# A change to a kernel

A Trainium2 kernel in raw Bass for eight cores. Each change is traced through the code before it is run; then its result is given, and at the end why.

## The inputs

From the reference program:

~~~python
kernel_name = 'mk_flamingo_gated_d1_seqx_r2_7ab65c'
~~~

The reference program's inputs, by name, type and shape, before any split over the cores:

~~~text
x: float32 [4, 1024, 512]
ctx_1024: float32 [4, 2048, 512]
mask_BxS2_ik0: int32 [4, 2048]
g_xattn: float32 [1]
g_ffn: float32 [1]
L0_xattn_Wq: float32 [512, 512]
L0_xattn_bq: float32 [512]
L0_xattn_Wk: float32 [512, 512]
L0_xattn_bk: float32 [512]
L0_xattn_Wv: float32 [512, 512]
L0_xattn_bv: float32 [512]
L0_ffn_m1: float32 [512, 64]
L0_ffn_m2: float32 [64, 32, 64]
L0_ffn_mb: float32 [32, 64]
L0_ffn_w1: float32 [512, 32, 64]
L0_ffn_w2: float32 [64, 32, 512]
L0_ffn_b2: float32 [512]
~~~

## The kernel

This version passes the check below. Parts that the changes do not touch are left out, as marked.

~~~python
from collections import namedtuple
from contextlib import ExitStack
from math import prod
import concourse.bass as bass
from concourse import mybir
F32 = mybir.dt.float32
F16 = mybir.dt.float16
I32 = mybir.dt.int32
ACT = mybir.ActivationFunctionType
ALU = mybir.AluOpType
AX_X = mybir.AxisListType.X
P = 128
B, SQ, SKV, D, H = 4, 1024, 2048, 512, 16
# ... lines 14 to 19 left out
DFF = D1 * D2
# ... lines 21 to 23 left out
N = 512
BANKS = 8
HG = P // W
GROUPS = H // HG
CC = SKV // N
JT = SKV // P
ST = N // P
# ... lines 31 to 33 left out
ITEMS = HG * ST * CC
assert N * CORES == B * SQ
# ... lines 36 to 43 left out
for _g in range(2, GROUPS):
    _next = [item for c in range(CC) for item in chunk_items(_g, c)]
    LATER += _next[:LEAD] + [("turn", _g - 1)] + _next[LEAD:]
LATER += [("turn", GROUPS - 1)]
# ... lines 48 to 58 left out
AT_W = {"k": 24576, "v": 32768, "q": 40960}
AT_SPILL, AT_PAIR_H, AT_PAIR_L = 49152, 57344, 65536
AT_OUT_H, AT_MASK, AT_ONES = 73728, 86016, 90112
AT_PROBS = {(0, 0): AT_STAGE[1], (0, 1): AT_W["k"], (1, 0): AT_W["v"], (1, 1): AT_PAIR_H}
AT_SUMS = (AT_PAIR_L, AT_OUT_H)
def norm_statistics(dve, n, moments, stats, small, step):
# ... lines 65 to 69 left out
    dve.tensor_tensor(gap, stats[:, :, 1], stats[:, :, 4], ALU.subtract)
    dve.tensor_tensor(tmp, stats[:, :, 2], stats[:, :, 5], ALU.add).then_inc(step, 1)
    dve.wait_ge(step, base + 2)
    dve.tensor_scalar(mean, total, 0.5, None, ALU.mult)
    dve.tensor_tensor(inv, gap, gap, ALU.mult)
    dve.tensor_scalar(rstd, tmp, 1.0 / D, EPS, ALU.mult, ALU.add).then_inc(step, 1)
    dve.wait_ge(step, base + 3)
    dve.scalar_tensor_tensor(var_eps, inv, 0.25, rstd, ALU.mult, ALU.add).then_inc(step, 1)
def norm_scale(dve, n, small, sqrt_done, step, unit=1.0):
# ... lines 79 to 83 left out
    dve.tensor_tensor(tmp, inv, inv, ALU.mult).then_inc(step, 1)
    dve.wait_ge(step, base + 6)
    dve.tensor_tensor(rstd, tmp, var_eps, ALU.mult).then_inc(step, 1)
    dve.wait_ge(step, base + 7)
    dve.tensor_scalar(tmp, rstd, -0.5 * unit, 1.5 * unit, ALU.mult, ALU.add).then_inc(step, 1)
    dve.wait_ge(step, base + 8)
    dve.tensor_tensor(rstd, inv, tmp, ALU.mult).then_inc(step, 1)
# ... lines 91 to 100 left out
def project(nc, ctx, arena, ident, banks, x, ctxT, mask, WqT, WkT, WvT, bq, bk, stacks, V, maxima, neg_max, shift, shift_loaded, w1, w2,
            w_spilled, spill_stored, g_attn, g_ffn, gate):
    K, Q = stacks
# ... lines 104 to 110 left out
    STEPS = [("K", 0, m) for m in range(GROUPS)] + [("T", 0, k) for k in range(KT)]
    STEPS += [("Q", 0, m) for m in range(GROUPS)] + [("V", 0, s) for s in range(ST)]
    for kind, c in (("K", 1), ("V", 1), ("K", 2), ("K", 3), ("V", 2), ("V", 3)):
        STEPS += [(kind, c, at) for at in range(ST)]
    assert GROUPS == ST and CC == 4
# ... lines 116 to 122 left out
    _first = number("K", 1, 1)
# ... lines 124 to 130 left out
    def sb(name, shape, dt):
        return ctx.enter_context(nc.sbuf_tensor(name, shape, dt))
    def sem(name):
        return ctx.enter_context(nc.semaphore("p_" + name))
    stage = [carve(arena, AT_STAGE[i], (KT, N), F32) for i in range(STAGES)]
    w_pair = {n: carve(arena, AT_W[n], (2, KT, D), F16) for n in "kvq"}
    w_h, w_l = ({n: w_pair[n][:, i] for n in "kvq"} for i in range(2))
    pair_h = carve(arena, AT_PAIR_H, (2, KT, N), F16)
    pair_l = carve(arena, AT_PAIR_L, (2, KT, N), F16)
    out_h = carve(arena, AT_OUT_H, (3, GROUPS, N), F16)
    out_l = V[:, 3 * ST:, :].rearrange("p j d -> p (j d)").bitcast(F16).rearrange("p (i g n) -> p i g n", i=2, g=GROUPS)
# ... lines 142 to 146 left out
    ones_h = carve(arena, AT_ONES, (N,), F16)[0:H * CC]
# ... lines 148 to 182 left out
    ROW_DMAS = 2 + GROUPS
# ... lines 184 to 209 left out
    def sync(sp):
        srcs = {"k": WkT, "v": WvT, "q": WqT}
        def load(name, halves=range(2)):
            n = load_of[name]
            for half in halves:
# ... lines 215 to 217 left out
                elif name[0] == "c":
                    c = int(name[1])
                    src = ctxT[half * HALF * P:(half + 1) * HALF * P, c * N:(c + 1) * N].rearrange(
# ... lines 221 to 224 left out
        def store(out, kind, c):
            sp.wait_ge(lo_done, LOS[number(kind, c, GROUPS - 1)] + 1)
            hi, lo = out_h[:, hi_buffer(kind, c)], out_l[:, lo_buffer(kind, c)[0]]
            low_at, high_at = (LO, (HI0, HI1)) if kind == "K" else (HI1, (HI0, LO))
            def rows(at, src, stored):
                for h in range(HG):
                    to = out[at:at + W, h, c] if kind == "K" else out[at:at + W, :, h, :]
# ... lines 232 to 246 left out
        for n, g in enumerate((g_attn, g_ffn)):
            sp.dma_start(gate[:, 0, n:n + 1], g.partition_broadcast(P)).then_inc(gates_loaded, 16)
        sp.wait_ge(bank_filled, number("T", 0, KT - 1) + 1)
        load("c1")
        store(K, "K", 0)
# ... lines 252 to 257 left out
        sp.dma_start(K[ONE_ROW:ONE_ROW + 1].rearrange("o h c g t -> o (h c g t)"), ones_h[:]).then_inc(rows_stored, 16)
        sp.dma_start(Q[MASK_ROW:MASK_ROW + 1].rearrange("o g h t -> o (g h t)"), ones_h[0:H, :]).then_inc(rows_stored, 16)
        sp.wait_ge(spread_ready, 1)
        for g in range(GROUPS):
            sp.dma_start(K[MASK_ROW:MASK_ROW + 1, :, :, g, :], mask_b[0:HG, :]).then_inc(rows_stored, 16)
        for c in range(1, CC):
            store(K, "K", c)
        sp.wait_ge(turn_left, 1)
        sp.dma_start(Q[ONE_ROW:ONE_ROW + 1, 0].rearrange("o h t -> o (h t)"), shift[:, 0, :]).then_inc(shift_loaded, 16)
    def gpsimd(pool):
# ... lines 268 to 273 left out
        def split_lo_of(name):
            for half in range(2):
                pool.wait_ge(split_hi, hi_number(name, half) + 1)
                pool.tensor_tensor(part(split_to(name, pair_l, w_l), half), part(source(name), half),
                                   part(split_to(name, pair_h, w_h), half), ALU.subtract
# ... lines 279 to 287 left out
        def spill_split(n):
            pool.wait_ge(spill_hi, n + 1)
            to = spill_out(n)
            pool.tensor_tensor(to[:, 1], spill_place(n), to[:, 0], ALU.subtract).then_inc(spill_lo, 1)
# ... lines 292 to 307 left out
    def scalar(act):
        def split(name, halves=range(2)):
            if name == "c1":
                act.wait_ge(bank_filled, number("Q", 0, GROUPS - 1) + 1)
            elif name == "c2":
                act.wait_ge(bank_filled, number("V", 0, ST - 1) + 1)
            elif name == "c3":
                act.wait_ge(bank_filled, number("V", 1, ST - 1) + 1)
            for half in halves:
                wait_loaded(act, name, half)
                act.activation(part(split_to(name, pair_h, w_h), half), part(source(name), half), ACT.Copy
                               ).then_inc(split_hi, 1)
        def leave(n):
            kind, c, at = STEPS[n]
            bank = bank_of(n)
            if kind == "K" and c >= 2 and at == 0:
                act.wait_ge(high_stored[f"K{c - 2}"], HIGHS)
            if kind == "K" and c >= 2:
                act.wait_ge(set_filled, 2 * (sets_of(c - 2)[-1] + 1))
            act.wait_ge(bank_filled, n + 1)
            if kind == "V":
# ... lines 329 to 333 left out
                act.activation(V[:, c * ST + at, :], bank, ACT.Copy).then_inc(values_out, 1)
                return
            if kind == "K":
                ins = act.activation(out_h[:, hi_buffer(kind, c), at, :], bank, ACT.Identity, bias=bk_f[:, at:at + 1])
            elif kind == "Q":
                if at == 0:
                    act.wait_ge(bias_ready, 1)
                ins = act.activation(out_h[:, hi_buffer(kind, c), at, :], bank, ACT.Identity, bias=bq_s[:, at:at + 1])
            else:
                ins = act.activation(pair_h[:, PAIR["x"], at, :], bank, ACT.Copy)
            ins.then_inc(hi_done, 1)
        def spill_hi_of(n):
            act.wait_ge(spill_loaded[n % SPILL_RING], 16 * (n // SPILL_RING + 1))
            if n >= OUT_RING:
                act.wait_ge(spill_stored[n % OUT_RING], 16 * (n // OUT_RING))
            act.activation(spill_out(n)[:, 0], spill_place(n), ACT.Copy).then_inc(spill_hi, 1)
        act.wait_ge(ident_ready, 1)
        act.activation(warm[:], ident[:, 0:1], ACT.Sqrt)
        for half in range(2):
# ... lines 353 to 362 stand in the diff
                split("c1")
            if (kind, c, at) == ("V", 0, ST - 1):
                split("c2")
            if (kind, c, at) == ("V", 1, ST - 1):
                split("c3")
            if (kind, c, at) == ("K", 2, 0):
                act.wait_ge(gates_loaded, 16 * 2)
                act.activation(gate[:, 1, :], gate[:, 0, :], ACT.Tanh)
            if n in SPILL_STEPS:
                spill_hi_of(SPILL_STEPS.index(n))
    def vector(dve):
        def weight_lo(name, halves=range(2)):
            for half in halves:
                dve.wait_ge(split_hi, hi_number(name, half) + 1)
                dve.tensor_tensor(part(split_to(name, pair_l, w_l), half), part(source(name), half),
                                  part(split_to(name, pair_h, w_h), half), ALU.subtract).then_inc(split_lo[name], 1)
        def leave(n):
# ... lines 380 to 383 left out
            if kind in "KQ" and at == 0:
                before = lo_buffer(kind, c)[1]
                if before is not None:
                    dve.wait_ge(before, LOWS)
            dve.wait_ge(hi_done, LOS[n] + 1)
            if kind == "T":
                ins = dve.tensor_tensor(pair_l[:, PAIR["x"], at, :], bank, pair_h[:, PAIR["x"], at, :], ALU.subtract)
            else:
                bias = bk_f if kind == "K" else bq_s
                ins = dve.scalar_tensor_tensor(out_l[:, lo_buffer(kind, c)[0], at, :], bank, bias[:, at:at + 1],
                                               out_h[:, hi_buffer(kind, c), at, :], ALU.add, ALU.subtract)
            ins.then_inc(lo_done, 1)
        def maximum(i, h):
# ... lines 397 to 400 left out
            dve.tensor_tensor_reduce(out=bank, in0=bank, in1=mask_b[:, c * N:(c + 1) * N], scale=1.0, scalar=LOWEST,
# ... lines 402 to 411 left out
        def norm_rows():
# ... lines 413 to 420 left out
            for s in range(ST):
                last = dve.tensor_scalar(rows[:, s, :], rows[:, s, :], moments[:, 2, s:s + 1], small[:, 4, s:s + 1],
                                         ALU.subtract, ALU.mult)
# ... lines 424 to 429 left out
        dve.tensor_scalar(bq_s[:], bq_f[:], SCALE, None, ALU.mult).then_inc(bias_ready, 1)
        for n, (kind, c, at) in enumerate(STEPS):
            if n > 0:
                leave(n - 1)
            if (kind, at) == ("Q", 1):
                dve.wait_ge(spread_loaded, 16)
                dve.tensor_scalar(mask_b[:], mask_spread, MASKED, -MASKED, ALU.mult, ALU.add).then_inc(spread_ready, 1)
# ... lines 437 to 446 left out
    def tensor(pe):
        def weight(name, cols):
            return lambda k: (w_h[name][:, k, cols], w_l[name][:, k, cols])
        def moving(name, cols=slice(0, N)):
            return lambda k: (pair_h[:, PAIR[name], k, cols], pair_l[:, PAIR[name], k, cols])
# ... lines 452 to 456 left out
        def step(n):
            kind, c, at = STEPS[n]
            bank = bank_of(n)
            cols = slice(at * P, (at + 1) * P)
            if kind == "T":
# ... lines 462 to 464 left out
                for s in range(ST):
                    last = pe.transpose(bank[:, s * P:(s + 1) * P], source("x")[:, s, cols], ident[:])
# ... lines 467 to 471 left out
            left, right = {"K": (weight("k", cols), moving(f"c{c}")),
                           "V": (moving(f"c{c}", cols), weight("v", slice(0, D)))}[kind]
            for k in range(KT):
                if kind == "K" and at == 0 and k % HALF == 0:
# ... lines 476 to 483 left out
        def queries():
            def products(w, lo, last):
                for m in range(GROUPS):
                    n = number("Q", 0, m)
                    cols = slice(m * P, (m + 1) * P)
                    if w is w_h and not lo:
                        pe.wait_ge(lo_done, LOS[number("K", 0, m)] + 1)
                    for k in range(KT):
# ... lines 492 to 494 left out
                        ins = pe.matmul(bank_of(n), w["q"][:, k, cols], x[:, PAIR["x"], k, :],
# ... lines 496 to 503 left out
        def first_keys():
            groups = [slice(m * P, (m + 1) * P) for m in range(GROUPS)]
            def products(w, pair, half, start=False):
                for m, cols in enumerate(groups):
                    for k in range(half * HALF, (half + 1) * HALF):
                        pe.matmul(banks[:, m, :], w["k"][:, k, cols], pair[:, PAIR["c0"], k, :],
# ... lines 510 to 518 left out
            for m, cols in enumerate(groups):
                pair_product(pe, banks[:, m, :], weight("k", cols), moving("c0"), range(HALF, KT), start=False
                             ).then_inc(bank_filled, 1)
        def maxima_set(i):
            c, g, s = SETS[i]
            pe.wait_ge(hi_done, LOS[number("K", c, g)] + 1)
# ... lines 525 to 528 left out
            for h in range(HG):
# ... lines 530 to 533 left out
                rows = slice(h * W, (h + 1) * W)
                last = pe.matmul(banks[:, RING + h, :], out_h[rows, hi_buffer("Q", 0), g, s * P:(s + 1) * P],
                                 out_h[rows, hi_buffer("K", c), g, :], start=True, stop=True)
# ... lines 537 to 548 left out
    return Stage(sync, gpsimd, scalar, vector, tensor, {
        "bank_filled": bank_filled, "steps": len(STEPS), "values_out": values_out, "set_free": set_free,
        "rows_stored": rows_stored, "rows": 16 * ROW_DMAS, "high_stored": high_stored, "highs": HIGHS,
        "low_stored": low_stored, "lows": LOWS, "c3_split": split_lo["c3"]})
def attend(nc, ctx, arena, before, ident, banks, x, bv, stacks, V, maxima, neg_max, shift, shift_loaded, w_spilled, spill_stored,
           x_f, heads, den, gate, w1_h, w1_l, w2_h, w2_l, m1, m2, mb, m1_f, m1_h, m1_l, m2_f, m2_1, m2_2, m1_ready, m2_ready, bias_ready):
    K, Q = stacks
    PAIRS = JT // 2
    UNITS = GROUPS * PAIRS
    QUADS = UNITS // 2
    QUADS_OF = PAIRS // 2
    SCORES = 2 * HG
    SCORE_RING, SLOT_RING, SUM_BANK, O_BANK, DEN_BANK = 3, 2, 5, 6, 7
    SLOT_BANK = SCORE_RING
    LAST_RING = SCORE_RING + 1
    LAST_SCORE = SCORES * PAIRS * (GROUPS - 1)
    assert LAST_SCORE % SCORE_RING == 0
    SPREAD = PAIRS * (GROUPS - 1) - 1
    EVEN = len(LATER) - 1
    items_of = [list(range(EVEN * u // SPREAD, EVEN * (u + 1) // SPREAD)) if u < SPREAD else [] for u in range(UNITS)]
# ... lines 569 to 571 left out
    ZERO_AT, HI_AT = UNITS - 7, UNITS - 4
# ... lines 573 to 577 left out
    def sums_before(quad):
        return 3 * quad - (quad == QUADS)
    def pool_heads(g):
        return HG - 1 if g < GROUPS - 1 else HG // 2
    def sum_banks(g):
        return banks[:, SUM_BANK + 1 - (HG - pool_heads(g)):SUM_BANK + 1, :]
    def sb(name, shape, dt):
        return ctx.enter_context(nc.sbuf_tensor(name, shape, dt))
    def sem(name):
        return ctx.enter_context(nc.semaphore("a_" + name))
    probs = {at: carve(arena, AT_PROBS[at], (HG, N), F32) for at in AT_PROBS}
    quad_sum = [carve(arena, at, (HG, N), F32) for at in AT_SUMS]
    selector = carve(arena, AT_ONES, (GROUPS, W), F32)
# ... lines 591 to 611 left out
    exp_done = sem("exp_done")
# ... lines 613 to 616 left out
    den_done = sem("den_done")
    den_copied = sem("den_copied")
    o_copied = sem("o_copied")
# ... lines 620 to 622 left out
    def sync(sp):
# ... lines 624 to 626 left out
        def load_weight(to, part, w, groups_done):
            if groups_done > 0:
                sp.wait_ge(exp_done, SCORES * PAIRS * groups_done)
            pieces, _, _, cols = w_spilled.shape
            to = to.rearrange("p k (m f) c -> p (k m) f c", f=cols // N)
            for f in range(cols // N):
                src = w_spilled[w * pieces // 2:(w + 1) * pieces // 2, :, part, f * N:(f + 1) * N]
                sp.dma_start(to[:, :, f, :], src.rearrange("n p c -> p n c")).then_inc(w_loaded, 16)
        sp.dma_start(mb_f[:], mb.rearrange("o (p c) -> (o p) c", p=P)).then_inc(mb_loaded, 16)
        sp.wait_ge(before["rows_stored"], before["rows"])
        sp.wait_ge(before["set_free"], HG * len(SETS))
        for name in ("Q0", "K3"):
            sp.wait_ge(before["high_stored"][name], before["highs"])
# ... lines 640 to 643 left out
        for at in (0, DL):
# ... lines 645 to 651 left out
        sp.wait_ge(exp_done, SCORES * PAIRS * (GROUPS - 1))
        for at in (0, DL):
# ... lines 654 to 656 left out
        for i, at in enumerate((BIAS_HI, BIAS_LO)):
# ... lines 658 to 661 left out
    def gpsimd(pool):
        pool.wait_ge(before["bank_filled"], before["steps"])
        pool.wait_ge(before["set_free"], HG * len(SETS))
        for name in ("K2", "K3"):
            pool.wait_ge(before["high_stored"][name], before["highs"])
        for quad in range(QUADS):
            total, own = quad_sum[quad % 2], pool_heads(quad // QUADS_OF)
            if quad >= 2:
                pool.wait_ge(den_done, quad - 1)
            pool.wait_ge(exp_done, SCORES * (2 * quad + 1))
            pool.tensor_tensor(total[:, 0:own], probs[0, 0][:, 0:own], probs[0, 1][:, 0:own], ALU.add
                               ).then_inc(pool_summed, 1)
            pool.wait_ge(exp_done, SCORES * (2 * quad + 1) + HG)
            pool.wait_ge(pool_summed, 3 * quad + 1)
            pool.tensor_tensor(total[:, 0:own], total[:, 0:own], probs[1, 0][:, 0:own], ALU.add
                               ).then_inc(pool_summed, 1)
            if quad < QUADS - 1:
                pool.wait_ge(exp_done, SCORES * (2 * quad + 2))
                pool.wait_ge(pool_summed, 3 * quad + 2)
                pool.tensor_tensor(total[:, 0:own], total[:, 0:own], probs[1, 1][:, 0:own], ALU.add
                                   ).then_inc(pool_summed, 1)
            if quad == RESIDUAL_AT[0] - 1:
                pool.wait_ge(bv_loaded, 16)
                pool.tensor_scalar(bv_f[:], bv_f[:], gate[:, 1, 0:1], None, ALU.mult).then_inc(bv_scaled, 1)
            if quad in RESIDUAL_AT:
                pool.wait_ge(x_loaded, 16)
                pool.wait_ge(bv_scaled, 1)
                rows = x_f[:, RESIDUAL_AT.index(quad), :]
                pool.tensor_tensor(rows, rows, bv_f[:], ALU.add)
            if quad == M1_AT[1]:
                pool.wait_ge(m1_hi, 1)
                pool.tensor_tensor(m1_l[:], m1_f[:], m1_h[:], ALU.subtract).then_inc(m1_ready, 1)
        pool.wait_ge(exp_done, SCORES * UNITS)
        pool.wait_ge(pool_summed, 3 * QUADS - 1)
        pool.wait_ge(m2_loaded, 16 * 2)
        pool.wait_ge(m2_hi, 1)
        rows = slice(DL, 2 * DL)
# ... lines 699 to 707 stand in the diff
            for q in range(SCORES):
                jj, h = divmod(q, HG)
                if h == 0 and u >= 2:
                    act.wait_ge(pv_done, 2 * (u - 2) + jj + 1)
                    act.wait_ge(pool_summed, 3 * (quad - 1) + (2 + jj if u % 2 else 1))
                    act.wait_ge(dve_summed, 2 * (u - 2) + jj + 1)
                act.wait_ge(scores_ready, SCORES * u + q + 1)
                act.activation(probs[u % 2, jj][:, h, :], banks[:, score_bank(SCORES * u + q), :], ACT.Exp
                               ).then_inc(exp_done, 1)
            if u == PAIRS:
                for stored in spill_stored:
                    act.wait_ge(stored, 16 * w_spilled.shape[0] // len(spill_stored))
            if u % PAIRS == 0 and u > 0:
                copy_o(u // PAIRS - 1)
            if u == 0:
                act.wait_ge(mb_loaded, 16)
                act.activation(mb_h[:, 0, :], mb_f[:], ACT.Copy).then_inc(mb_hi, 1)
            if u == M1_AT[0]:
                act.wait_ge(m1_loaded, 16 * 2)
                act.activation(m1_h[:], m1_f[:], ACT.Copy).then_inc(m1_hi, 1)
# ... lines 728 to 736 stand in the diff
            bank = banks[:, SLOT_BANK + n % SLOT_RING, :]
            dve.wait_ge(slot_filled, n + 1)
            if kind == "turn":
                dve.tensor_copy(shift[:, g, :], bank[0:HG * ST, 0:P]).then_inc(slot_free, 1)
                return
            _, _, c, h, s = LATER[n]
            column = item_column(h, s, c)
            dve.tensor_reduce(maxima[:, g, column:column + 1], bank, AX_X, ALU.max).then_inc(slot_free, 1)
            if LATER[n] == chunk_items(g, CC - 1)[-1]:
                dve.wait_ge(slot_free, n + 1)
                dve.tensor_reduce(neg_max[:, 0:HG * ST], maxima[:, g, :].rearrange("p (r c) -> p r c", c=CC),
                                  AX_X, ALU.max, negate=True).then_inc(neg_max_ready, 1)
        def add(u, jj):
            g, p = divmod(u, PAIRS)
            total, terms = sum_banks(g), probs[u % 2, jj][:, pool_heads(g):HG, :]
            dve.wait_ge(exp_done, SCORES * u + HG * (jj + 1))
# ... lines 753 to 759 left out
        def copy_sum(g):
            dve.wait_ge(dve_summed, 2 * PAIRS * (g + 1) - (g == GROUPS - 1))
            if g > 0:
                dve.wait_ge(den_done, QUADS_OF * g)
            dve.tensor_copy(quad_sum[g % 2][:, pool_heads(g):HG, :], sum_banks(g)).then_inc(sum_copied, 1)
        dve.wait_ge(before["rows_stored"], before["rows"])
        dve.memset(selector[:], 0.0).then_inc(zeros_ready, 1)
        dve.wait_ge(zeros_ready, 1)
        for g in range(GROUPS):
            dve.memset(selector[:, g, g:g + 1], 1.0).then_inc(selector_ready, 1)
        for u in range(UNITS):
# ... lines 771 to 780 left out
            if u == ZERO_AT:
                dve.wait_ge(exp_done, SCORES * PAIRS * (GROUPS - 1))
                dve.memset(m2_2[0:DL, :], 0.0).then_inc(m2_zeros, 1)
                dve.wait_ge(mb_hi, 1)
                dve.tensor_tensor(mb_h[:, 1, :], mb_f[:], mb_h[:, 0, :], ALU.subtract).then_inc(mb_lo, 1)
# ... lines 786 to 788 left out
        add(UNITS - 1, 0)
        copy_sum(GROUPS - 1)
    def tensor(pe):
        def stacked(name):
            pe.wait_ge(before["high_stored"][name], before["highs"])
            pe.wait_ge(before["low_stored"][name], before["lows"])
        def slot(n):
# ... lines 796 to 799 left out
            elif n == 0:
                pe.wait_ge(before["values_out"], JT)
                pe.wait_ge(before["set_free"], HG * (len(SETS) - 1) + 1)
# ... lines 803 to 808 left out
            pe.matmul(bank, Q[0:ONE_ROW, g, h, s * P:(s + 1) * P], K[0:ONE_ROW, h, c, g, :],
                      start=True, stop=True).then_inc(slot_filled, 1)
        def scores(u, q):
            g, p = divmod(u, PAIRS)
            jj, h = divmod(q, HG)
            j, n = 2 * p + jj, SCORES * u + q
            if n == 0:
                pe.wait_ge(before["rows_stored"], before["rows"])
                stacked("Q0")
            if g == 0 and q == 0 and j % ST == 0:
                stacked(f"K{j // ST}")
            if p == 0 and q == 0:
                pe.wait_ge(shift_loaded, 16 * (g + 1))
            if n < SCORE_RING:
                pe.wait_ge(before["values_out"], JT - ST + n + 1)
            if n >= LAST_SCORE + LAST_RING:
                pe.wait_ge(exp_done, n - LAST_RING + 1)
            elif n >= LAST_SCORE + SCORE_RING:
                pe.wait_ge(slot_free, len(LATER))
            elif n >= SCORE_RING:
                pe.wait_ge(exp_done, n - SCORE_RING + 1)
            pe.matmul(banks[:, score_bank(n), :], K[0:ROWS, h, j // ST, g, j % ST * P:(j % ST + 1) * P], Q[0:ROWS, g, h, :],
                      start=True, stop=True).then_inc(scores_ready, 1)
        def values(u, jj):
            g, p = divmod(u, PAIRS)
            pe.wait_ge(exp_done, SCORES * u + HG * (jj + 1))
            if u == 0 and jj == 0:
                pe.wait_ge(before["values_out"], JT)
                pe.wait_ge(before["set_free"], HG * len(SETS))
            if p == 0 and jj == 0 and g > 0:
                pe.wait_ge(o_copied, g)
            for h in range(HG):
                last = pe.matmul(banks[h * W:(h + 1) * W, O_BANK, :], V[:, 2 * p + jj, g * P + h * W:g * P + (h + 1) * W],
                                 probs[u % 2, jj][:, h, :], start=(p == 0 and jj == 0), stop=(p == PAIRS - 1 and jj == 1))
            last.then_inc(pv_done, 1)
        def sum_keys(g, terms, heads_of, start, stop):
            for h in heads_of:
                last = pe.matmul(banks[h * W:(h + 1) * W, DEN_BANK, :], selector[:, g, :], terms[:, h, :],
                                 start=start, stop=stop)
            return last
        def denominators(quad):
            g = quad // QUADS_OF
            if quad == 0:
                pe.wait_ge(selector_ready, GROUPS)
            pe.wait_ge(pool_summed, sums_before(quad + 1))
            last = sum_keys(g, quad_sum[quad % 2], range(pool_heads(g)), quad == 0, False)
            if quad % QUADS_OF == QUADS_OF - 1:
                pe.wait_ge(sum_copied, g + 1)
                last = sum_keys(g, quad_sum[g % 2], range(pool_heads(g), HG), g == 0, False)
            last.then_inc(den_done, 1)
        for u in range(UNITS):
            todo = items_of[u]
            for q in range(SCORES):
                scores(u, q)
                if u == SPREAD and q == TURN_AT:
                    slot(EVEN)
                elif u < SPREAD:
                    for n in todo[len(todo) * q // SCORES:len(todo) * (q + 1) // SCORES]:
                        slot(n)
                if q % HG == VALUES_AT and u > 0:
                    values(u - 1, q // HG)
            if u % 2 and u > 1:
# ... lines 871 to 878 stand in the diff
def ffn(nc, ctx, arena, before, ident, banks, stacks, V, x_f, heads, den, gate, m1_h, m1_l, m2_1, m2_2, m1_ready, m2_ready, bias_ready, b2,
        w1_h, w1_l, w2_h, w2_l, out):
    QT = DFF // N
    ITEMS = ST * QT
    GB = N // D2
    RT = N // P
    AT_XT, AT_LR, PREPS = 0, 1, 2
    PREP_BANK, Y_BANK = 7, 6
    MIDS, MID_BANK, BEHIND = 4, 2, 3
    TURN_BANK = MID_BANK
    TURNS, LAST = 4, ITEMS - 1
    DEN_BANK, WARM_TURNS, SPLIT_TURNS = [0] + [5] * (ST - 1), 32, 5
    ROWS_BANK = [PREP_BANK, 1]
    STEPS = 9
    HEADS_BANK = [PREP_BANK, 4] + [PREP_BANK] * (ST - 2)
    def sb(name, shape, dt):
        return ctx.enter_context(nc.sbuf_tensor(name, shape, dt))
    def sem(name):
        return ctx.enter_context(nc.semaphore("f_" + name))
    x1 = V[:, 2 * QT:2 * QT + ST, :]
    scale = sb("scale", [P, ST * H], F32)
    xn = V[:, 2 * QT + ST:2 * QT + 2 * ST, :]
    K, Q = stacks
    xT_h, xT_l = (K[:, i, :, GROUPS - 1, :] for i in range(2, 4))
    lr_h = carve(arena, AT_PROBS[0, 0], (N,), F16)
    lr_l = carve(arena, AT_PROBS[0, 0] + 1024, (N,), F16)
    peak = sb("peak", [P, 2, GB], F32)
    goes_on = carve(arena, AT_PROBS[0, 0] + 2048, (N,), F32)
    is_peak = carve(arena, AT_PROBS[0, 1], (2, N), F32)
    count = carve(arena, AT_PROBS[0, 1] + 4096, (2, N), F32)
    act_pair = carve(arena, AT_PROBS[1, 0], (2, 2, N), F16)
    act_f = carve(arena, AT_PROBS[1, 0] + 4096, (2, N), F32)
    aT = carve(arena, AT_PROBS[1, 1], (TURNS, 2 * RT, P), F16)
    result = carve(arena, AT_SUMS[0] + 4096, (2, D), F32)
    b2_f = carve(arena, AT_SUMS[0], (D,), F32)
    b2_g = carve(arena, AT_SUMS[0] + 2048, (D,), F32)
# ... lines 915 to 918 left out
    b2_loaded = sem("b2_loaded")
    zeros_ready = sem("zeros_ready")
    eps_ready = sem("eps_ready")
    b2_ready = sem("b2_ready")
# ... lines 923 to 926 left out
    prep_free = sem("prep_free")
    den_turned = sem("den_turned")
    inverted = sem("inverted")
    x1_done = sem("x1_done")
    ln_step = sem("f_ln_step")
    sqrt_done = sem("f_sqrt_done")
    biased = sem("biased")
    logits_filled = sem("logits_filled")
    mid_filled = sem("mid_filled")
    w2_done = sem("w2_done")
    peak_done = sem("peak_done")
    is_peak_done = sem("is_peak_done")
# ... lines 939 to 944 stand in the diff
    last_high = sem("last_high")
    last_low = sem("last_low")
    result_ready = sem("result_ready")
    result_stored = [sem(f"result_stored{i}") for i in range(2)]
    def part(tensor, half):
        return tensor[:, half * HALF:(half + 1) * HALF]
    def prep_number(s, kind):
        return PREPS * s + kind + 1
    def sync(sp):
        sp.wait_ge(before["den_done"], before["sums"] - 2)
        sp.dma_start(b2_f[:], b2.partition_broadcast(P)).then_inc(b2_loaded, 16)
        def store(s):
            sp.wait_ge(result_ready, s + 1)
            sp.dma_start(out[s * P:(s + 1) * P, :], result[:, s % 2, :]).then_inc(result_stored[s % 2], 16)
        for u in range(LAST):
            sp.wait_ge(low_done, u + 1)
            if u >= TURNS:
                sp.wait_ge(w2_done, u - TURNS + 1)
            sp.dma_start_transpose(aT[:, u % TURNS], act_pair[:, u % 2].rearrange("p i n -> p (i n)")).then_inc(turned[u % TURNS], 16)
            if u % QT == QT - 2 and u >= QT:
                store(u // QT - 1)
        store(ST - 1)
# ... lines 967 to 980 stand in the diff
            act.activation(small[:, 3, s:s + 1], small[:, 2, s:s + 1], ACT.Sqrt, bias=eps[:]).then_inc(sqrt_done, 1)
        def xT_hi(s):
            act.wait_ge(prep_filled, prep_number(s, AT_XT) + 1)
            act.activation(xT_h[:, :, s * P:(s + 1) * P], banks[:, PREP_BANK, :].rearrange("p (k t) -> p k t", t=P), ACT.Copy
                           ).then_inc(prep_hi, 1)
        def first_hi():
            for half in range(2):
                act.wait_ge(prep_filled, half + 1)
                act.activation(part(xT_h, half)[:, :, 0:P], banks[:, ROWS_BANK[half], 0:HALF * P].rearrange("p (k t) -> p k t", t=P),
                               ACT.Copy).then_inc(prep_hi, 1)
        def lr_hi(s):
            act.wait_ge(prep_filled, prep_number(s, AT_LR) + 1)
            act.activation(lr_h[:, s * P:(s + 1) * P], banks[:, PREP_BANK, 0:P], ACT.Copy).then_inc(prep_hi, 1)
        def high(u):
            act.wait_ge(act_done, u + 1)
# ... lines 996 to 1001 stand in the diff
            act.activation(aT[:, LAST % TURNS, 0:RT].rearrange("p f t -> p (f t)"), banks[:, TURN_BANK, :], ACT.Relu
                           ).then_inc(last_high, 1)
        act.wait_ge(eps_ready, 1)
        root(0)
        first_hi()
        lr_hi(0)
        for u in range(ITEMS):
            s, q = divmod(u, QT)
            if u < LAST:
                high(u)
            if u == 0:
                root(1)
# ... lines 1014 to 1024 left out
    def vector(dve):
        def preset():
            dve.wait_ge(before["pv_done"], before["values"] - 3)
            dve.wait_ge(before["pool_summed"], before["pool_sums"])
# ... lines 1029 to 1033 left out
        def denominators(tiles):
            dve.wait_ge(den_turned, tiles[-1] + 1)
            cols = slice(tiles[0] * H, (tiles[-1] + 1) * H)
            dve.reciprocal(scale[:, cols], banks[:, DEN_BANK[tiles[0]], cols]).then_inc(inverted, len(tiles))
        def scaled_heads(s):
            bank = banks[:, HEADS_BANK[s], :]
            dve.wait_ge(heads_turned, s + 1)
            dve.wait_ge(inverted, s + 1)
            dve.tensor_tensor(xn[:, s, :].rearrange("p (h w) -> p h w", w=W), bank.rearrange("p (h w) -> p h w", w=W),
                              scale[:, s * H:(s + 1) * H].unsqueeze(2).to_broadcast([P, H, W]), ALU.mult).then_inc(heads_left, 1)
        def residual(s):
            dve.wait_ge(heads_left, s + 1)
            dve.scalar_tensor_tensor(x1[:, s, :], xn[:, s, :], gate[:, 1, 0:1], x_f[:, s, :], ALU.mult, ALU.add).then_inc(x1_done, 1)
            dve.wait_ge(x1_done, s + 1)
            dve.bn_stats(stats[:, s, :], x1[:, s, :]).then_inc(ln_step, 1)
        def statistics(s):
# ... lines 1050 to 1052 left out
            dve.tensor_scalar(gap, even_mean, odd_mean, 0.5, ALU.subtract, ALU.mult)
            dve.tensor_scalar(moments[:, 2, s:s + 1], even_mean, odd_mean, 0.5, ALU.add, ALU.mult)
            dve.tensor_scalar(sq, even_sq, odd_sq, 1.0 / D, ALU.add, ALU.mult).then_inc(ln_step, 1)
            dve.wait_ge(ln_step, STEPS * s + 2)
            dve.scalar_tensor_tensor(var, gap, gap, sq, ALU.mult, ALU.add).then_inc(ln_step, 1)
            dve.wait_ge(ln_step, STEPS * s + 3)
            dve.tensor_scalar(var_eps, var, EPS, None, ALU.add).then_inc(ln_step, 1)
        def norm(s):
# ... lines 1061 to 1064 left out
            dve.scalar_tensor_tensor(tmp, inv, inv, var_eps, ALU.mult, ALU.mult).then_inc(ln_step, 1)
            dve.wait_ge(ln_step, STEPS * s + 6)
            dve.tensor_scalar(tmp, tmp, -0.5, 1.5, ALU.mult, ALU.add).then_inc(ln_step, 1)
            dve.wait_ge(ln_step, STEPS * s + 7)
            dve.tensor_tensor(rstd, inv, tmp, ALU.mult).then_inc(ln_step, 1)
            dve.wait_ge(ln_step, STEPS * s + 8)
            dve.tensor_scalar(xn[:, s, :], x1[:, s, :], moments[:, 2, s:s + 1], rstd, ALU.subtract, ALU.mult).then_inc(ln_step, 1)
        def xT_lo(s):
            dve.wait_ge(prep_hi, prep_number(s, AT_XT) + 1)
            dve.tensor_tensor(xT_l[:, :, s * P:(s + 1) * P], banks[:, PREP_BANK, :].rearrange("p (k t) -> p k t", t=P),
                              xT_h[:, :, s * P:(s + 1) * P], ALU.subtract).then_inc(prep_free, 1)
        def first_lo():
            for half in range(2):
                dve.wait_ge(prep_hi, half + 1)
                dve.tensor_tensor(part(xT_l, half)[:, :, 0:P], banks[:, ROWS_BANK[half], 0:HALF * P].rearrange("p (k t) -> p k t", t=P),
                                  part(xT_h, half)[:, :, 0:P], ALU.subtract).then_inc(prep_free, 1)
        def lr_lo(s):
            dve.wait_ge(prep_hi, prep_number(s, AT_LR) + 1)
# ... lines 1083 to 1092 stand in the diff
                                     aT[:, LAST % TURNS, 0:RT].rearrange("p f t -> p (f t)"), ALU.max, ALU.subtract
                                     ).then_inc(last_low, 1)
        def finish(u):
            if u < 0 or u % QT != QT - 1:
                return
            s = u // QT
            dve.wait_ge(w2_done, u + 1)
            dve.wait_ge(biased, s + 1)
            if s >= 2:
                dve.wait_ge(result_stored[s % 2], 16 * (s // 2))
            dve.scalar_tensor_tensor(result[:, s % 2, :], banks[:, Y_BANK, :], gate[:, 1, 1:2], x1[:, s, :],
                                     ALU.mult, ALU.add).then_inc(result_ready, 1)
        def mask(u):
            par = u % 2
            logits = banks[:, par, :].rearrange("p (g d) -> p g d", d=D2)
            dve.wait_ge(logits_filled, u + 1)
            dve.tensor_reduce(peak[:, par, :], logits, AX_X, ALU.max).then_inc(peak_done, 1)
            dve.wait_ge(peak_done, u + 1)
            dve.tensor_tensor(is_peak[:, par, :].rearrange("p (g d) -> p g d", d=D2), logits,
                              peak[:, par, :].unsqueeze(2).to_broadcast([P, GB, D2]), ALU.is_equal
                              ).then_inc(is_peak_done, 1)
            dve.wait_ge(is_peak_done, u + 1)
            dve.tensor_tensor_scan(count[:, par, :], goes_on[:], is_peak[:, par, :], 0.0, ALU.mult, ALU.add
                                   ).then_inc(count_done, 1)
# ... lines 1117 to 1122 stand in the diff
        denominators(range(1))
        scaled_heads(0)
        residual(0)
        statistics(0)
        norm(0)
        denominators(range(1, ST))
        first_lo()
        scaled_heads(1)
        dve.wait_ge(zeros_ready, 3)
        lr_lo(0)
        residual(1)
        mask(0)
        for u in range(ITEMS):
            s, q = divmod(u, QT)
            activations(u)
            if u == 0:
                statistics(1)
            if u == 2:
                lr_lo(1)
# ... lines 1142 to 1155 stand in the diff
                    scaled_heads(s + 1)
                    residual(s + 1)
                    statistics(s + 1)
                if q == 1:
                    norm(s + 1)
                if q == 2:
                    xT_lo(s + 1)
        low_last()
        for u in range(ITEMS - BEHIND, ITEMS):
            finish(u)
    def tensor(pe):
        bank = banks[:, PREP_BANK, :]
        def turn_den(s):
            pe.matmul(banks[:, DEN_BANK[s], s * H:(s + 1) * H], den[:, s * P:(s + 1) * P],
                      ident[:].rearrange("p (h w) -> p w h", w=W)[:, 0:GROUPS, :], start=True, stop=True
                      ).then_inc(den_turned, 1)
        def turn_heads(s):
            if s > 1:
                pe.wait_ge(prep_free, prep_number(s, 0))
            for g in range(GROUPS):
                last = pe.transpose(banks[:, HEADS_BANK[s], g * P:(g + 1) * P], heads[:, g, s * P:(s + 1) * P], ident[:])
# ... lines 1177 to 1187 left out
        def controller(s):
            rows = slice(s * P, (s + 1) * P)
# ... lines 1190 to 1195 left out
        def logits(u):
            s, q = divmod(u, QT)
            rows, cols = slice(s * P, (s + 1) * P), slice(q * N, (q + 1) * N)
# ... lines 1199 to 1203 left out
            pe.matmul(banks[:, u % 2, :], lr_l[:, rows], m2_2[:, cols], start=False, stop=True).then_inc(logits_filled, 1)
        def first(u, tiles=range(KT)):
            s, q = divmod(u, QT)
            rows = slice(s * P, (s + 1) * P)
            if u >= MIDS and tiles[0] == 0:
                pe.wait_ge(act_done, u - MIDS + 1)
            if u == HEADS_BANK[1] - MID_BANK:
                pe.wait_ge(heads_left, 2)
            pair_product(pe, banks[:, MID_BANK + u % MIDS, :], lambda k: (xT_h[:, k, rows], xT_l[:, k, rows]),
                         lambda k: (w1_h[:, k, q, :], w1_l[:, k, q, :]), tiles, start=(tiles[0] == 0), stop=(tiles[-1] == KT - 1)
                         ).then_inc(mid_filled, 1)
        def turn_last():
            pe.wait_ge(act_done, LAST + 1)
            for a in range(RT):
                last = pe.transpose(banks[:, TURN_BANK, a * P:(a + 1) * P], act_f[:, LAST % 2, a * P:(a + 1) * P], ident[:])
            last.then_inc(last_turned, 1)
        def second(u):
            if u < 0:
                return
            s, q = divmod(u, QT)
            if u == LAST:
                pe.wait_ge(last_low, 1)
            else:
                pe.wait_ge(turned[u % TURNS], 16 * (u // TURNS + 1))
            if q == 0 and s > 0:
                pe.wait_ge(result_ready, s)
            pair_product(pe, banks[:, Y_BANK, :], lambda a: (aT[:, u % TURNS, a, :], aT[:, u % TURNS, RT + a, :]),
# ... lines 1231 to 1239 stand in the diff
        for n in range(WARM_TURNS):
            pe.transpose(banks[:, Y_BANK, 0:P], ident[:], ident[:])
        turn_rows(0)
        for n in range(SPLIT_TURNS):
            pe.transpose(banks[:, Y_BANK, 0:P], ident[:], ident[:])
        pe.wait_ge(m1_ready, 1)
        controller(0)
        pe.wait_ge(before["w_loaded"], 16 * 8)
        first(0, range(HALF))
        pe.wait_ge(m2_ready, 2)
        pe.wait_ge(bias_ready, 16 * 2)
        logits(0)
        first(0, range(HALF, KT))
        for u in range(ITEMS):
            s, q = divmod(u, QT)
# ... lines 1255 to 1271 left out
        second(LAST - 2)
        turn_last()
        second(LAST - 1)
        second(LAST)
    return Stage(sync, gpsimd, scalar, vector, tensor, {})
def build(nc, x, ctxT, mask, g_attn, g_ffn, WqT, bq, WkT, bk, WvT, bv, m1, m2, mb, w1, w2, b2, out):
    with ExitStack() as ctx:
        def sb(name, shape, dt):
            return ctx.enter_context(nc.sbuf_tensor(name, shape, dt))
        ident = sb("ident", [P, P], F32)
        banks = ctx.enter_context(nc.psum_tensor("banks", [P, BANKS, N], F32))
        shift_loaded = ctx.enter_context(nc.semaphore("shift_loaded"))
        K = sb("K_stack", [P, HG, CC, GROUPS, N], F16)
        Q = sb("Q_stack", [P, GROUPS, HG, N], F16)
        V = sb("V", [P, JT, D], F32)
        maxima = sb("maxima", [P, GROUPS, ITEMS], F32)
        neg_max = sb("neg_max", [P, P], F32)
        shift = sb("shift", [HG * ST, GROUPS, P], F16)
        w_spilled = nc.dram_tensor("w_spilled", (2 * KT * 2, P, 2, DFF // 2), F16).ap()
        spill_stored = [ctx.enter_context(nc.semaphore(f"spill_stored{i}")) for i in range(4)]
        gate = sb("gate", [P, 2, 2], F32)
        arena = sb("arena", [P, ARENA // 2], F16)
        projected = project(nc, ctx, arena, ident, banks, x, ctxT, mask, WqT, WkT, WvT, bq, bk, (K, Q), V, maxima, neg_max, shift,
                            shift_loaded, w1, w2, w_spilled, spill_stored, g_attn, g_ffn, gate)
        x_f = carve(arena, AT_SPILL, (ST, D), F32)
        heads = carve(arena, AT_W["q"], (GROUPS, N), F32)
        den = carve(arena, AT_OUT_H + 8192, (N,), F32)
# ... lines 1299 to 1303 left out
        m2_1 = K[:, 0, :, GROUPS - 1, :]
        m1_ready, m2_ready, bias_ready = (ctx.enter_context(nc.semaphore(name)) for name in ("m1_ready", "m2_ready", "bias_ready"))
        w1_l = carve(arena, AT_STAGE[0], (KT, DFF // N, N), F16)
        w1_h, w2_h, w2_l = (K[:, :, :, g, :] for g in range(3))
        attended = attend(nc, ctx, arena, projected.sems, ident, banks, x, bv, (K, Q), V, maxima, neg_max, shift, shift_loaded,
                          w_spilled, spill_stored, x_f, heads, den, gate, w1_h, w1_l, w2_h, w2_l, m1, m2, mb, m1_f, m1_h, m1_l,
                          m2_f, m2_1, m2_2, m1_ready, m2_ready, bias_ready)
        fed = ffn(nc, ctx, arena, attended.sems, ident, banks, (K, Q), V, x_f, heads, den, gate, m1_h, m1_l, m2_1, m2_2,
                  m1_ready, m2_ready, bias_ready, b2, w1_h, w1_l, w2_h, w2_l, out)
# ... lines 1313 to 1338 left out
def kernel(x, ctx_1024, mask_BxS2_ik0, g_xattn, g_ffn, L0_xattn_Wq, L0_xattn_bq, L0_xattn_Wk, L0_xattn_bk,
# ... lines 1340 to 1362 left out
    rows = a(x).reshape(CORES, N, D)
    ctxT = a(ctx_1024).transpose(0, 2, 1)
    masks = a(mask_BxS2_ik0)[:, None, :].repeat(H, axis=1).reshape(B, H * CC, N)
    per_core = []
    for core in range(CORES):
# ... lines 1368 to 1372 left out
    out = nc.dram_tensor("out_x", (N, D), _mybir.dt.float32, kind="ExternalOutput").ap()
# ... lines 1374 to 1376 left out
~~~

## The check

Each version is built for the chip and then run in the instruction-level simulator with its race detector on. The run must end, and the outputs must be finite and agree with the reference within bounds. A version can fail by a data race, a semaphore race, a deadlock, NaN or inf, wrong values, a read of memory that it has not written, or a refusal by the build. The simulator fills memory that was never written with NaN and refuses most reads of bytes that still belong to an earlier tile. The race detector takes semaphore waits and drains, with what follows from them, as order. Queue order serves between TensorE's matmuls and transposes, except in the row-tile case below; on another engine it does not order a compute instruction's write after an earlier compute instruction's read, whatever the distance. It also counts as data races, when nothing orders them, two engines on one PSUM bank and 32-partition quadrant, reads included; two matmuls from different row tiles of one tiling mode into one bank and quadrant; and two Pool instructions in which different Q7 cores both read or both write the same 16 partitions, the cores being counted from each operand's start partition. A wait on an engine's compute instruction covers its earlier compute instructions. Most reads of SBUF or PSUM bytes last written under another tensor's name are refused, padding included.

## Change 1, to the kernel above

~~~diff
--- before.py
+++ after.py
@@ -353,10 +353,11 @@
             split("k", [half])
             split("c0", [half])
         norm_root(act, 0, small, sqrt_done, ln_step)
-        split("q")
         act.wait_ge(consts_loaded, 16 * 2)
         for n, (kind, c, at) in enumerate(STEPS):
             leave(n)
+            if (kind, c) == ("K", 0) and at < 2:
+                split("q", [at])
             if (kind, at) == ("T", KT - 1):
                 split("v")
             if (kind, at) == ("Q", GROUPS - 1):
@@ -699,9 +700,13 @@
         by_n = lambda t: t[rows, :].rearrange("p (q n) -> p q n", n=N)
         pool.tensor_tensor(m2_1[rows], by_n(m2_f), by_n(m2_2), ALU.subtract).then_inc(m2_ready, 1)
     def scalar(act):
-        def copy_o(g):
+        def copy_o(g, pieces=(slice(0, N),)):
             act.wait_ge(pv_done, 2 * PAIRS * (g + 1))
-            act.activation(heads[:, g, :], banks[:, O_BANK, :], ACT.Copy).then_inc(o_copied, 1)
+            for cols in pieces:
+                act.activation(heads[:, g, cols], banks[:, O_BANK, cols], ACT.Copy).then_inc(o_copied, 1)
+        def copy_den(cols):
+            act.wait_ge(den_done, QUADS + 1)
+            act.activation(den[:, cols], banks[:, DEN_BANK, cols], ACT.Copy).then_inc(den_copied, 1)
         act.wait_ge(before["c3_split"], 2)
         for u in range(UNITS):
             quad = u // 2
@@ -728,9 +733,9 @@
         act.wait_ge(m2_loaded, 16 * 2)
         act.activation(m2_1[0:DL], m2_f[0:DL, :].rearrange("p (q n) -> p q n", n=N), ACT.Copy).then_inc(m2_ready, 1)
         act.activation(warm[:], ident[:, 0:1], ACT.Sqrt)
-        copy_o(GROUPS - 1)
-        act.wait_ge(den_done, QUADS + 1)
-        act.activation(den[:], banks[:, DEN_BANK, :], ACT.Copy).then_inc(den_copied, 1)
+        copy_den(slice(0, P))
+        copy_o(GROUPS - 1, (slice(0, P), slice(P, N)))
+        copy_den(slice(P, N))
     def vector(dve):
         def slot(n):
             kind, g = LATER[n][:2]
@@ -871,8 +876,8 @@
                 denominators(u // 2 - 1)
         values(UNITS - 1, 0)
         denominators(QUADS - 1)
+        sum_keys(GROUPS - 1, probs[1, 1], range(HG), False, True).then_inc(den_done, 1)
         values(UNITS - 1, 1)
-        sum_keys(GROUPS - 1, probs[1, 1], range(HG), False, True).then_inc(den_done, 1)
     return Stage(sync, gpsimd, scalar, vector, tensor, {
         "den_done": den_done, "sums": QUADS + 1, "den_copied": den_copied, "o_copied": o_copied, "w_loaded": w_loaded,
         "pv_done": pv_done, "values": 2 * UNITS, "pool_summed": pool_summed, "pool_sums": 3 * QUADS - 1, "sum_copied": sum_copied})
@@ -939,6 +944,7 @@
     count_done = sem("count_done")
     act_done = sem("act_done")
     high_done = sem("high_done")
+    relu_done = sem("relu_done")
     low_done = sem("low_done")
     turned = [sem(f"turned{i}") for i in range(TURNS)]
     last_turned = sem("last_turned")
@@ -967,14 +973,28 @@
         for k in range(2):
             sp.wait_ge(result_stored[k], 16 * ST // 2)
     def gpsimd(pool):
-        pool.wait_ge(m2_ready, 2)
-        pool.wait_ge(b2_loaded, 16)
-        pool.tensor_scalar(b2_g[:], b2_f[:], gate[:, 1, 1:2], None, ALU.mult).then_inc(b2_ready, 1)
-        pool.wait_ge(b2_ready, 1)
-        for s in range(ST):
+        def low(u):
+            pool.wait_ge(relu_done, u + 1)
+            if u > 0:
+                pool.wait_ge(low_done, u)
+            pool.tensor_tensor(act_pair[:, u % 2, 1], act_f[:, u % 2, :], act_pair[:, u % 2, 0], ALU.subtract).then_inc(low_done, 1)
+        def bias(s, lows):
+            pool.wait_ge(low_done, lows)
             pool.wait_ge(w2_done, QT * s + 1)
             pool.wait_ge(ln_step, STEPS * (s + 1))
             pool.tensor_tensor(x1[:, s, :], x1[:, s, :], b2_g[:], ALU.add).then_inc(biased, 1)
+            pool.wait_ge(biased, s + 1)
+        pool.wait_ge(m2_ready, 2)
+        for u in range(LAST):
+            low(u)
+            if u == 0:
+                pool.wait_ge(low_done, 1)
+                pool.wait_ge(b2_loaded, 16)
+                pool.tensor_scalar(b2_g[:], b2_f[:], gate[:, 1, 1:2], None, ALU.mult).then_inc(b2_ready, 1)
+                pool.wait_ge(b2_ready, 1)
+            if u > 0 and u % QT == 0:
+                bias(u // QT - 1, u + 1)
+        bias(ST - 1, LAST)
     def scalar(act):
         def root(s):
             act.wait_ge(ln_step, STEPS * s + 3)
@@ -996,6 +1016,8 @@
             if u >= 2:
                 act.wait_ge(turned[(u - 2) % TURNS], 16 * ((u - 2) // TURNS + 1))
             act.activation(act_pair[:, u % 2, 0], act_f[:, u % 2, :], ACT.Relu).then_inc(high_done, 1)
+            act.wait_ge(high_done, u + 1)
+            act.activation(act_f[:, u % 2, :], act_f[:, u % 2, :], ACT.Relu).then_inc(relu_done, 1)
         def high_last():
             act.wait_ge(last_turned, 1)
             act.wait_ge(w2_done, LAST - TURNS + 1)
@@ -1083,10 +1105,6 @@
             rows = slice(DL, 2 * DL)
             dve.tensor_tensor(lr_l[rows, s * P:(s + 1) * P], banks[rows, PREP_BANK, 0:P], lr_h[rows, s * P:(s + 1) * P],
                               ALU.subtract).then_inc(prep_free, 1)
-        def low(u):
-            dve.wait_ge(high_done, u + 1)
-            dve.scalar_tensor_tensor(act_pair[:, u % 2, 1], act_f[:, u % 2, :], 0.0, act_pair[:, u % 2, 0],
-                                     ALU.max, ALU.subtract).then_inc(low_done, 1)
         def low_last():
             dve.wait_ge(last_high, 1)
             dve.scalar_tensor_tensor(aT[:, LAST % TURNS, RT:].rearrange("p f t -> p (f t)"), banks[:, TURN_BANK, :], 0.0,
@@ -1117,6 +1135,8 @@
         def activations(u):
             dve.wait_ge(mid_filled, u + 2)
             dve.wait_ge(count_done, u + 1)
+            if u >= 2:
+                dve.wait_ge(low_done, u - 1)
             dve.scalar_tensor_tensor(act_f[:, u % 2, :], count[:, u % 2, :], 1.0, banks[:, MID_BANK + u % MIDS, :],
                                      ALU.is_equal, ALU.mult).then_inc(act_done, 1)
         preset()
@@ -1142,14 +1162,11 @@
             if q == 3 and 0 < s < ST - 1:
                 lr_lo(s + 1)
             if u == 0:
-                low(u)
                 norm(1)
             if u + 1 < ITEMS:
                 mask(u + 1)
             if u == 0:
                 xT_lo(1)
-            if 0 < u < LAST:
-                low(u)
             finish(u - BEHIND)
             if 0 < s < ST - 1:
                 if q == 0:
@@ -1231,9 +1248,11 @@
                          lambda a: (w2_h[:, q, a, :], w2_l[:, q, a, :]), range(RT),
                          start=(q == 0), stop=(q == QT - 1)).then_inc(w2_done, 1)
         pe.wait_ge(before["den_copied"], 1)
+        turn_den(0)
         pe.wait_ge(before["o_copied"], GROUPS)
-        turn_den(0)
         turn_heads(0)
+        pe.wait_ge(before["o_copied"], GROUPS + 1)
+        pe.wait_ge(before["den_copied"], 2)
         for s in range(1, ST):
             turn_den(s)
         turn_heads(1)
~~~

### Trace

1. Hunks in order.
 - `project` scalar: `split("q")` leaves its place before the `STEPS` loop. Halves 0 and 1 now follow `leave(0)` and `leave(1)` (steps K,0,0 and K,0,1). It touches `split_hi` and the q pair.
 - `attend` scalar: `copy_o` gains pieces, and `copy_den(cols)` is new. It touches `heads`, `den`, banks 6 and 7, `o_copied`, `den_copied`.
 - End of `attend` scalar: order is now den columns 0:128, heads of the last group in columns 0:128 and 128:512, then den columns 128:512.
 - `attend` tensor: the last `sum_keys` on `probs[1, 1]` moves in front of `values(UNITS - 1, 1)`.
 - `ffn`: new `relu_done`; the low half of the activation pair moves from Vector to Pool as `low(u)`; Pool's bias loop is interleaved; ScalarE adds an in-place Relu on `act_f`; Vector loses `low` and gains a wait on `low_done` in `activations`.
 - `ffn` tensor: `turn_den(0)` and `turn_heads(0)` run after the first copies, and the rest after `o_copied` GROUPS+1 and `den_copied` 2.

2. The q split. Could the order of `split_hi` increments change? k and c0 come before it and v, c1 after it, in both versions, so the numbers stay if `hi_number` follows that order (its definition is left out). Could `leave(0)` wait for something that needs q? For K with c = 0 it waits only for `bank_filled` 1, and `first_keys` uses `weight("k")` and `moving("c0")`. PE's first use of `w["q"]` is in `queries`, which waits for `lo_done` of the K steps. No printed line closes a cycle. The Pool and Vector prologues are left out.

3. The moved `sum_keys`. Sizes: D = 512 and H = 16; with heads of width W = 32, HG = 4, GROUPS = 4, SCORES = 8, JT = 16, PAIRS = 8, UNITS = 32, QUADS = 16. The final unit is u = 31, whose second key tile is in `probs[1, 1]`. ScalarE writes it with the exps numbered 252 to 255, which bring `exp_done` to 253, ..., 256. Question: what makes PE wait for `exp_done` 256 before it reads `terms = probs[1, 1]` for h in range(4)?
 - Before the change `values(31, 1)` came first, with `pe.wait_ge(exp_done, SCORES * u + HG * (jj + 1))` = 248 + 8 = 256.
 - `sum_keys` itself contains no wait.
 - Now in front stand `values(31, 0)`, which waits for 252, and `denominators(15)`.
 - The last scores, n = 255, wait for `exp_done` n - LAST_RING + 1 = 252.

4. Does `denominators(15)` cover it indirectly? It waits for `pool_summed` `sums_before(16)` = 48 - 1 = 47. Pool's quad 15 makes 46 after `exp_done` 8 * 31 = 248 and 47 after 248 + 4 = 252. The third addition is skipped because of `if quad < QUADS - 1`. Pool's wait for `exp_done` 256 comes after all these increments and so gives nothing to the 47. It also waits for `sum_copied` 4: `copy_sum(3)` needs `dve_summed` 2 * 8 * 4 - 1 = 63, last raised by `add(31, 0)`, which waits for 248 + 4 = 252. Some lines of the Vector loop are left out, but they stand before `add(UNITS - 1, 0)`; no printed line there waits for 256. So the strongest order PE holds is 252, and the four exps that write `probs[1, 1]` are unordered with PE's reads of the same bytes. Queue order does not cross engines. ScalarE even starts these exps from `scores_ready` 253 to 256, close to the moment PE goes on.

5. `copy_den(slice(0, P))` waits for `den_done` QUADS + 1 = 17: 16 from `denominators` and one from the moved call. The count is right. It reads bank 7 while `values(31, 1)` writes bank 6, different banks. `copy_o(3, ...)` waits for `pv_done` 64, and values give 2 * 32 = 64. `o_copied` reaches 3 for groups 0 to 2, then 4 and 5; PE's waits at 4 and 5 match.

6. `ffn` head on PE. `turn_den(0)` waits for `den_copied` 1 and reads `den[:, 0:128]`, written by the first copy, under the same carved tensor. It writes bank 0. All exps precede that copy on ScalarE, and a wait covers the earlier ones, so bank 0 is free. `turn_heads(0)` waits for `o_copied` 4 and reads `heads[:, g, 0:128]`: groups 0 to 2 whole and group 3's first piece, all covered. But where does it write? `HEADS_BANK[0]` = PREP_BANK = 7, columns g * 128, for g = 0 to 3. The `attend` stage has DEN_BANK = 7, and `copy_den(slice(P, N))` reads `banks[:, 7, 128:512]` after both `copy_o` pieces. That read raises `den_copied` to 2, and PE waits for 2 only after `turn_heads(0)`. The transposes for g = 1, 2, 3 therefore overwrite denominators that ScalarE has yet to read. Even g = 0 shares the bank and all quadrants. The Trainium skill's PSUM page says that two engines on one bank and quadrant at once collide. This is a second unordered pair. ScalarE's own queue runs the 384-column heads copy before this read, so overlap or premature overwriting is likely in time as well.

7. Pool `low(u)`. It reads `act_f[:, u % 2]` after `relu_done` u + 1 and `act_pair` half 0, written before that on ScalarE (`high_done` waited for there). It writes half 1 after ScalarE's wait on `turned` of u - 2, inherited through `relu_done`. All operands are in SBUF, so Pool may take them. Consecutive `low`s are ordered by `low_done` u.

8. Reuse of `act_f`. `activations(u)` for u >= 2 waits for `low_done` u - 1, meaning `low(u - 2)` done, which also follows the Relu. At u = 15 it waits for 14, and `low(13)` gives 14. `turn_last` reads slot 15 % 2 = 1, which no Relu touches because `high` runs for u < 15. ScalarE's in-place Relu is elementwise on equal operands and comes after `high_done` u + 1, so the Copy-like first Relu has read.

9. Liveness in `ffn`. At u = 4 Pool does `low(4)`, then `bias(0, 5)`, which needs `w2_done` 1 and `ln_step` 9. `second(0)` needs `turned[0]` from `low_done` 1. `activations(7)` waits for `low_done` 6, after the bias, and `finish(3)` at u = 6 needs `biased` 1; neither feeds `w2_done` 1. Middle: `bias(1, 9)` needs `w2_done` 5 and `ln_step` 18, both earlier work. Last: `bias(3, 15)` needs `w2_done` 13, and `finish(15)` comes afterwards. No cycle in printed lines.

10. Weighing. Both faults are in the printed code and carry no ordering on any schedule. The first met is PE's `sum_keys` over `probs[1, 1]` against exps 252 to 255, in the `attend` tail; the bank 7 conflict between `turn_heads(0)` and the second `copy_den` comes just after. Wrong numbers could follow from either, but a race detector should report the unordered access before values are compared. The forecast is a data race.

Verdict before the run: it fails with a data race (chance of passing: 3 in 100).

### Result

The version failed with a data race.

~~~text
RaceCondition: Single-core race (core 0)
READ(arena) without proper synchronization with prior op WRITE(arena) which is Activation instruction #331, but this READ is only synchronized with Activation instructions through #330.
Prior Instruction I-1477 : ACT Activation wait:S[a_scores_ready]>=253 out=[dt.float32@arena_set+14336:[[22784, 128], [1, 512]]] in=[dt.float32@banks_set:[[4096, 128], [1, 512]], 0, 1, 0] func=ActivationFunctionType.Exp  update:S[a_exp_done]++1
Current Instruction I-4607 :  PE Matmult out=[dt.float32@banks_set+3584:[[4096, 32], [1, 512]]] in=[dt.float32@arena_set+14336:[[22784, 128], [1, 512]], dt.float32@arena_set+22624:[[22784, 128], [1, 32]]] start_tensor_calc=False stop_tensor_calc=True tile_size=(128, 32) tile_position=(0, 0) 
~~~

## Trying a fix

Steps 3 and 4 found it: PE's Matmult I-4607 is the moved `sum_keys` on `probs[1, 1]`; Activation #331, I-1477, waiting for scores 253, is its first exp; #330 is the previous one, `exp_done` 252. A wait for 256 is missing. Step 6's bank 7 conflict is mended too.

~~~diff
--- before.py
+++ after.py
@@ -877,4 +877,5 @@
         values(UNITS - 1, 0)
         denominators(QUADS - 1)
+        pe.wait_ge(exp_done, SCORES * UNITS)
         sum_keys(GROUPS - 1, probs[1, 1], range(HG), False, True).then_inc(den_done, 1)
         values(UNITS - 1, 1)
@@ -896,5 +897,5 @@
     ROWS_BANK = [PREP_BANK, 1]
     STEPS = 9
-    HEADS_BANK = [PREP_BANK, 4] + [PREP_BANK] * (ST - 2)
+    HEADS_BANK = [MID_BANK + 1, 4] + [PREP_BANK] * (ST - 2)
     def sb(name, shape, dt):
         return ctx.enter_context(nc.sbuf_tensor(name, shape, dt))
~~~

The wait for `exp_done` 256 covers all four exps and needs nothing from the moved call. `turn_heads(0)` now writes bank 3, whose last exps precede `den_copied` 1, so the second `copy_den` keeps bank 7. `first(1)` reuses bank 3 after `controller(0)`, likely ordered behind `scaled_heads(0)` through the left-out waits of `turn_rows`. No count changes. The remaining risk is a later fault in the `ffn` rewrite, which the first message may have hidden. Chance of passing: 82 in 100.

The patched version passed the check.

The pass confirms that the patched version holds every order the simulator checks; it was not run on a chip. The wait for 256 cures the reported race and keeps the moved `sum_keys` before `values(31, 1)`, which waits for the same count itself. The bank 3 hunk was not tested alone. Waiting for `den_copied` 2 before `turn_heads(0)` would also do, but gives up its early start. The forecast's order of `first(1)` behind `scaled_heads(0)` rests on left-out lines.

## Why change 1 failed

The rule comes from the overview page of the Trainium skill: engines run in parallel and synchronize only through semaphores. Before the change, the wait inside `values(UNITS - 1, 1)` stood in front of `sum_keys`, which has none of its own, and so covered its reads. A chip could therefore sum stale or partly written probabilities into the denominators, so the harm is real.

The trace in hindsight. Steps 3 and 4 decided it.

Step 8 is false where it says slot 1 is one "which no Relu touches". `high(u)` runs for u < 15, so the Relus of u = 1, 3, ..., 13 rewrite slot 1. What protects `turn_last` is that `activations(15)` waits for `low_done` 14, and `turn_last` waits for `act_done` 16.

Step 6's second fault, `turn_heads(0)` in bank 7 against the second `copy_den`, follows from the code, but no run reported it. The patched version does not have it: `HEADS_BANK[0]` is `MID_BANK + 1` = 3. Before the change, the whole bank was copied before `den_copied` 1.

Steps 2 and 4 leaned partly on left-out lines. The pass clears the q split and the Pool lows for the simulator.

To carry over. When a call that contains no wait is moved ahead of one that waits, recount the semaphore value that still covers each buffer it reads or writes. When a copy is split so that its reader starts early, check that nothing released on another engine by the first piece reads or writes a PSUM bank and quadrant still to be read.
